# A change to a kernel

A Trainium2 kernel in raw Bass. Each change is traced through the code before it is run; then its result is given, and at the end why.

## The inputs

From the reference program:

~~~python
kernel_name = 'mk_decoder_postln_d1_seqx_r8_c9b5de'
~~~

The reference program's inputs, by name, type and shape:

~~~text
x: float32 [2, 512, 128]
ctx_1024: float32 [2, 32, 128]
L0_attn_Wq: float32 [128, 128]
L0_attn_bq: float32 [128]
L0_attn_Wk: float32 [128, 128]
L0_attn_bk: float32 [128]
L0_attn_Wv: float32 [128, 128]
L0_attn_bv: float32 [128]
L0_attn_Wo: float32 [128, 128]
L0_attn_bo: float32 [128]
L0_attn_rel_key: float32 [256, 8]
L0_xattn_ln_g: float32 [128]
L0_xattn_ln_b: float32 [128]
L0_xattn_Wq: float32 [128, 1024]
L0_xattn_Wkv: float32 [128, 2048]
L0_xattn_Wm: float32 [128, 1024]
L0_xattn_Wo: float32 [1024, 128]
L0_xattn_bo: float32 [128]
L0_ffn_wg: float32 [128, 8]
L0_ffn_W: float32 [8, 128, 128]
L0_ffn_b: float32 [8, 128]
~~~

## The kernel

This version passes the check below. Parts that the changes do not touch are left out, as marked.

~~~python
from contextlib import ExitStack
import concourse.bass as bass
from concourse import mybir
from concourse.alu_op_type import AluOpType as ALU
F32 = mybir.dt.float32
F32R = mybir.dt.float32r
BF16 = mybir.dt.bfloat16
ACT = mybir.ActivationFunctionType
AX = mybir.AxisListType
P = 128
NB, S, E = 2, 512, 128
T = S // P
EPS = 1e-5
NEG = -1e30
H, HD, REL = 16, 8, 256
QI = P // H
GI = 32
GT = GI // QI
G = S // GI
WIN = S - QI
TW = WIN + GI
SCALE_A = HD ** -0.5
def chunks(g):
    return -(-GI * (g + 1) // P)
TR0 = [sum(chunks(k) for k in range(g)) for g in range(G + 1)]
NTR = TR0[G]
assert NTR % 4 == 0
XD, M = 64, 32
NP = 8
KEYS = S + M
KH = KEYS // 2
NU = NP * T
SCALE_B = XD ** -0.5
NE, CAP = 8, NB * S // 8
EXPERT_BANKS = (2, 0, 6)
X2T_BANKS = (0, 5)
TT = NB * T
PREP_1 = (1, 3, 5, 7)
X_PLUS_BO = (10, 14)
SETUP = (9, 11, 13)
WO_0, LN_0, APPLY_0, LN_1, APPLY_1, XN_0 = 17, 18, 20, 21, 23, 24
PIECES_0 = (25, 26, 27, 28)
LNS = ((0, "attention"), (0, "inner"), (1, "attention"), (1, "inner"), (0, "memories"), (1, "memories"))
LN_MORE = 2 * T + 1
LN_BEGIN, LN = 2 * T + 1, 3 * T + 1
N_LOADS_A, N_LOADS_B = 5, 11
OWN = (slice(0, XD), slice(XD, 2 * XD))
OTHER = OWN[::-1]
TOKENS = (slice(0, S), slice(M, KEYS))
MEMORIES = (slice(S, KEYS), slice(0, M))
MEM, Q, K, V = range(4)
Q_REP_PARTS = ((0, slice(0, P)), (0, slice(P, S)), (1, slice(0, S)))
A_PJ, V_PJ, G_PJ = 7, 10, 2
A_Q, A_K = 3, 6
V_MEM = 6
def decoder_layer(nc, x, ctx, wq, bq, wk, bk, wv, bv, wo, bo, rel, ln_g, ln_b, xwq, xwkv, xwm, xwo, xbo,
                  wg, we, be, out):
    with ExitStack() as stack:
        def sb(name, shape, dt=F32):
            return stack.enter_context(nc.sbuf_tensor(name, shape, dt))
        def sem(name):
            return stack.enter_context(nc.semaphore(name))
# ... lines 63 to 65 left out
        before = sb("before", [P, P], BF16)
# ... lines 67 to 110 left out
        q_high = [sb(f"q_high{k}", [P, 2, S], F32R) for k in range(2)]
        q_low = [sb(f"q_low{k}", [P, 2, S], F32R) for k in range(2)]
        k_split = [sb(f"k_split{k}", [P, 2, KEYS], F32R) for k in range(2)]
        q_raw, k_raw = sb("q_raw", [P, S]), sb("k_raw", [P, S])
# ... lines 115 to 132 left out
        q_scratch = nc.dram_tensor("q_scratch", (NB, P, S), F32, kind="Internal").ap()
        bank = stack.enter_context(nc.psum_tensor("bank", [P, 8, 512], F32))
        ld_x, ld_q, ld_rel, ld_a, ld_b = [sem("ld_x0"), sem("ld_x1")], sem("ld_q"), sem("ld_rel"), sem("ld_a"), sem("ld_b")
        ld_pair = [sem("ld_pair0"), sem("ld_pair1")]
# ... lines 137 to 146 left out
        pe_pj, a_pj, v_pj, g_pj = sem("pe_proj"), sem("a_proj"), sem("v_proj"), sem("g_proj")
# ... lines 148 to 156 left out
        passed = {name: sem(f"passed_{name}") for name in ("pool", "pe", "dve")}
        def stand_alone(eng, name):
            eng.sem_inc(passed[name])
        block = stack.enter_context(nc.Block())
        @block.sync
        def _(sp):
# ... lines 163 to 170 left out
            for b in range(NB):
# ... lines 172 to 181 left out
                if b == 0:
# ... lines 183 to 186 left out
                    for n, row in ((1, bo), (2, xbo)):
                        sp.dma_start(bias_rows[:, n, :],
                                     row.rearrange("(a n) -> a n", a=1).broadcast_to([P, E])).then_inc(ld_b, 16)
                    sp.dma_start(bcols[:, 2:3], ln_g.rearrange("(p a) -> p a", a=1)).then_inc(ld_b, 16)
                    sp.dma_start(bcols[:, 3:4], ln_b.rearrange("(p a) -> p a", a=1)).then_inc(ld_b, 16)
# ... lines 192 to 195 left out
            def load_pair(p, k):
                for j, src in enumerate((xwq[:, bass.ds(p * P, P)], xwkv[:, bass.ds(p * P, P)],
                                         xwkv[:, bass.ds(p * P + NP * P, P)], xwm[:, bass.ds(p * P, P)])):
                    sp.dma_start(w_pair[k][:, j, :], src).then_inc(ld_pair[k], 16)
            load_pair(0, 0)
            load_pair(1, 1)
            for b in range(NB):
                with sp.Fori(1 - b, NP // 2) as r:
                    for k in range(2):
                        sp.wait_ge(pe_pj, r * 8 + (b * 4 * NP + 4 * (k - 1)))
                        load_pair(r * 2 + k, k)
            for n in range(NB):
# ... lines 208 to 211 left out
        def _(pool):
            def masked(out, base, mult, pattern, op, fill, n):
                pool.wait_ge(g_const, n)
                pool.affine_select(out=out, in_=out, compare_op=op, fill=fill, base=base, pattern=pattern,
                                   channel_multiplier=mult).then_inc(g_const, 1)
# ... lines 217 to 234 left out
            def build(gg):
                k, b, g = gg % 2, gg // G, gg % G
                if g == 0:
                    pool.wait_ge(a_prep, b + 1)
                if gg >= 2:
                    pool.wait_ge(pe_sa, GT * (gg - 1))
                cols = qT[b][:, GI * g:GI * (g + 1)].unsqueeze(2).broadcast_to([P, GI, H])
                pool.tensor_tensor(q_heads[k][:], cols, head_mask[:].unsqueeze(1).broadcast_to([P, GI, H]),
                                   ALU.mult).then_inc(g_build, 1)
                for n, (row, part) in enumerate(Q_REP_PARTS):
                    if row == b and part.start == GI * g:
                        pool.wait_ge(sc_r[n], 16 * QI)
                if b > 0:
                    pool.wait_ge(g_build, 2 * gg + 1)
                n = QI * HD
                part = slice(n * b, n * (b + 1))
                rep = q_rep[part, :, GI * g:GI * (g + 1)].rearrange("p h (t i) -> p t i h", i=QI)
                pick = head_mask[part, QI * b:QI * (b + 1)].unsqueeze(1).unsqueeze(3).broadcast_to([n, GT, QI, H])
                pool.tensor_tensor(q_pos[k][0:n].rearrange("p (t i) h -> p t i h", i=QI), rep, pick,
                                   ALU.mult).then_inc(g_build, 1)
                if b > 0:
                    pool.wait_ge(g_build, 2 * gg + 2)
            def rsqrt(n):
                pool.wait_ge(v_ln, LN * n + LN_BEGIN)
                pool.tensor_tensor(rstd[:, 0:T], var_eps[:, 0:T], power[:, 0:T], ALU.pow).then_inc(g_pow, 1)
                pool.wait_ge(g_pow, n + 1)
            def normalise(u, i):
                pool.wait_ge(v_rcb, u * 2 + 1)
                stand_alone(pool, "pool")
                row = prob_b[i][:, 0, :]
                pool.tensor_scalar(row, row, stat_b[:, 2, 0:1], 1.0, ALU.mult,
                                   ALU.mult).then_inc(g_nb, 1)
            def add_bias(tile, n):
                pool.tensor_tensor(tile[:], tile[:], bias_rows[:, n:n + 1, :].broadcast_to([P, T, E]),
                                   ALU.add).then_inc(g_bias, 1)
            for gg in range(NB * G):
                if gg in X_PLUS_BO:
                    b = X_PLUS_BO.index(gg)
                    pool.wait_ge(pe_prep, 4 * b + 1)
                    pool.wait_ge(ld_b, 16 * N_LOADS_B)
                    add_bias(x_sb[b], 1)
                if gg == LN_0 + 3:
                    rsqrt(0)
                if gg == LN_1 + 3:
                    rsqrt(1)
                build(gg)
            def split_q(pg, k):
                pool.wait_ge(a_pj, pg * A_PJ + A_Q)
                for h in range(2):
                    if h == 1:
                        pool.wait_ge(g_pj, pg * G_PJ + 1)
                    stand_alone(pool, "pool")
                    pool.tensor_tensor(q_low[k][OWN[h], h, :], q_raw[OWN[h], :], q_high[k][OWN[h], h, :].bitcast(F32),
                                       ALU.subtract).then_inc(g_pj, 1)
                pool.wait_ge(g_pj, pg * G_PJ + 2)
            def unit(pg, k, it, slot=None):
                u = pg * 4 + it
                if slot != NB * NU - 1:
                    normalise(u + 1, 1 - it % 2)
                if it == 1 and (slot is None or slot < NB * NU - T):
                    pool.wait_ge(g_nb, u + 2)
                    split_q(pg + 1, 1 - k)
                if slot in (0, 1):
                    rsqrt(2 + slot)
                if slot == NU:
                    rsqrt(4)
            pool.wait_ge(v_ln, 2 * LN)
            add_bias(x1[0], 2)
            pool.wait_ge(g_bias, 3)
            split_q(0, 0)
            normalise(0, 0)
            for b in range(NB):
                for it in range(T):
                    unit(b * NP, 0, it, b * NU + it)
                with pool.Fori(0, NP // 2 - 1) as r:
                    for k in (1, 0):
                        for it in range(T):
                            unit(r * 2 + (b * NP + 2 - k), k, it)
                for it in range(T):
                    unit(b * NP + NP - 1, 1, it, b * NU + NU - T + it)
            rsqrt(5)
            for t in range(TT):
                part = parts[t % 3]
# ... lines 318 to 327 left out
        def _(act):
            def copy(out, in_, done):
                act.activation(out, in_, ACT.Copy).then_inc(done, 1)
# ... lines 331 to 335 left out
            def less_rel0(out, in_):
                act.activation(out, in_, ACT.Identity, bias=minus_rel0[:], scale=1.0).then_inc(a_set, 1)
# ... lines 338 to 341 left out
            def prep_q(b, n):
                act.wait_ge(pe_prep, 4 * b + 2)
                act.activation(qT[b][:], bank[:, n, :], ACT.Identity, bias=bcols[:, 4:5],
                               scale=SCALE_A).then_inc(a_prep, 1)
            def xn_evac(b):
                act.wait_ge(pe_xn, b + 1)
                act.activation(xnT[b][:], bank[:, 7, :], ACT.Identity, bias=bcols[:, 3:4],
                               scale=bcols[:, 2:3]).then_inc(a_xn, 1)
            def exp_a(gg, t):
                act.wait_ge(v_maxa, GT * gg + t + 1)
                n = GI * (gg % G + 1)
                act.activation(prob_a[gg % 2][:, t, 0:n], bank[:, t, 0:n], ACT.Exp,
                               bias=stat_a[:, 0, gg % 2, t:t + 1], scale=1.0,
                               accum_out=stat_a[:, 1, gg % 2, t:t + 1]).then_inc(a_expa, 1)
            def piece(pg, k, j):
                act.wait_ge(pe_pj, pg * 4 + (j + 1))
                if j == Q:
                    act.activation(q_raw[:], bank[:, 7, :], ACT.Copy, scale=SCALE_B).then_inc(a_pj, 1)
                    for h in range(2):
                        act.activation(q_high[k][OWN[h], h, :], bank[OWN[h], 7, :], ACT.Copy,
                                       scale=SCALE_B).then_inc(a_pj, 1)
                if j == K:
                    copy(k_raw[:], bank[:, 7, :], a_pj)
                    for h in range(2):
                        copy(k_split[k][OWN[h], h, TOKENS[h]], bank[OWN[h], 7, :], a_pj)
                if j == V:
                    copy(v_pair[k][:], bank[:, 7, :].rearrange("p (t n) -> p t n", n=P), a_pj)
            def exp_b(u, h, i):
                act.wait_ge(v_maxb, u * 2 + (h + 1))
                act.activation(prob_b[i][:, h, :].rearrange("p (c n) -> p c n", c=2), bank[:, 2 * h:2 * h + 2, 0:KH],
                               ACT.Exp, bias=stat_b[:, 0, h:h + 1], scale=1.0,
                               accum_out=stat_b[:, 1, h:h + 1]).then_inc(a_expb, 1)
# ... lines 374 to 382 left out
            for gg in range(NB * G):
                if gg == PREP_1[1]:
                    prep_q(1, 7)
                if gg in SETUP:
                    n = SETUP.index(gg)
                    act.wait_ge(pe_set, n + 2)
                    if n < 2:
                        copy(weT[:, 4 * n:4 * n + 4, :], bank[:, 7, :].rearrange("p (e f) -> p e f", f=E), a_set)
                    else:
                        copy(ctxT[:], bank[:, 7, 0:NB * M], a_set)
                if gg == XN_0:
                    act.wait_ge(ld_b, 16 * N_LOADS_B)
                    xn_evac(0)
                if gg in PIECES_0[Q:]:
                    piece(0, 0, PIECES_0.index(gg))
                if gg + 1 < NB * G:
                    exp_a(gg + 1, 0)
                for t in range(GT):
                    if gg + 1 < NB * G and t < GT - 1:
                        exp_a(gg + 1, t + 1)
                    if gg == NB * G - 1 and t < 2:
                        exp_b(0, t, 0)
                    n = gg // G * NTR + TR0[gg % G] + t
# ... lines 406 to 409 left out
            def unit(pg, k, it, slot=None):
                u = pg * 4 + it
                last = slot == NB * NU - 1
                act.wait_ge(pe_trb, u * 2 + 2)
                copy(probT_b[1][:], bank[:, 5, :].rearrange("p (c n) -> p c n", n=P), a_evb)
                if not last:
                    exp_b(u + 1, 0, 1 - it % 2)
                    exp_b(u + 1, 1, 1 - it % 2)
                act.wait_ge(pe_pvb, u + 1)
                p = slot // T % NP if slot is not None else pg - pg_row[0]
                copy(outT_b[:, bass.ds(p, 1), it * P:(it + 1) * P], bank[:, 6, 0:P].unsqueeze(1), a_ob)
                if it != 2 and (slot is None or slot < NB * NU - T):
                    piece(pg + 1, 1 - k, (Q, K, None, V)[it])
                if slot == 3:
                    xn_evac(1)
            pg_row = [0]
            for b in range(NB):
                pg_row[0] = b * NP
                for it in range(T):
                    unit(b * NP, 0, it, b * NU + it)
                with act.Fori(0, NP // 2 - 1) as r:
                    for k in (1, 0):
                        for it in range(T):
                            unit(r * 2 + (b * NP + 2 - k), k, it)
                for it in range(T):
                    unit(b * NP + NP - 1, 1, it, b * NU + NU - T + it)
            for b in range(NB):
                act.wait_ge(pe_m, 2 * b + 1)
                copy(x2T[:, b * S:(b + 1) * S], bank[:, X2T_BANKS[b], :], a_m)
# ... lines 439 to 441 left out
            def scaled_parts(t):
                act.wait_ge(pe_y, t + 1)
                if t >= 3:
                    act.wait_ge(v_fin, 2 * (t - 3) + 1)
                for e in range(4):
                    act.activation(parts[t % 3][:, e, :], bank[:, EXPERT_BANKS[t % 3] + 1, e * E:(e + 1) * E], ACT.Copy,
                                   scale=coef[:, t, 4 + e:5 + e]).then_inc(a_part, 1)
# ... lines 449 to 455 left out
        def _(pe):
            def transpose_to(out, in_, k=P):
                return pe.transpose(out, in_, ident[0:k, 0:k])
            def add_xbo(n):
                return pe.matmul(bank[:, n, :], ones_row[:], xbo_row[:].unsqueeze(1).broadcast_to([1, T, E]),
                                 start=False, stop=True, skip_group_check=True)
# ... lines 462 to 466 left out
            def setup(n):
                if n == 0:
                    pe.wait_ge(ld_b, 16 * N_LOADS_B)
                    pe.wait_ge(v_prep, 6)
                else:
                    pe.wait_ge(a_set, n + 4)
                if n < 2:
                    for e in range(4):
                        last = transpose_to(bank[:, 7, e * E:(e + 1) * E], we_sb[:, 4 * n + e, :])
                else:
                    last = transpose_to(bank[:, 7, 0:NB * M], ctx_sb[:], NB * M)
                last.then_inc(pe_set, 1)
            def prep_x(b):
                pe.wait_ge(ld_x[b], 16)
                for t in range(T):
                    last = transpose_to(bank[:, 7, t * P:(t + 1) * P], x_sb[b][:, t, :])
                last.then_inc(pe_prep, 1)
            def prep(b, j, n):
                if j < 2:
                    pe.matmul(bank[:, n, :], wqkv[:, j, :], xT[:], start=True, stop=True).then_inc(pe_prep, 1)
                else:
                    for t in range(T):
                        last = pe.matmul(bank[:, n, t * E:(t + 1) * E], xT[:, t * P:(t + 1) * P], wqkv[:, 2, :],
                                         start=True, stop=True)
                    last.then_inc(pe_prep, 1)
            def scores_a(gg, t):
                b, g = gg // G, gg % G
                if t == 0:
                    pe.wait_ge(g_build, 2 * (gg + 1))
                if g == 0 and t == 0:
                    pe.wait_ge(v_prep, b * 3 + 2)
                if gg == 0 and t == 0:
                    pe.wait_ge(ld_toep, 16 * QI)
                if gg > 0:
                    pe.wait_ge(a_expa, GT * (gg - 1) + t + 1)
                n = GI * (g + 1)
                q0 = GI * g + QI * t
                tile = slice(QI * t, QI * (t + 1))
                near = max(0, q0 - REL)
                if near:
                    pe.matmul(bank[:, t, 0:near], q_heads[gg % 2][:, tile, :], kT[b][:, 0:near], start=True, stop=True)
                pe.matmul(bank[:, t, near:n], q_heads[gg % 2][:, tile, :], kT[b][:, near:n], start=True, stop=False)
                pe.matmul(bank[:, t, near:n], q_pos[gg % 2][:, tile, :], toep[:, WIN - q0 + near:WIN - q0 + n],
                          start=False, stop=True).then_inc(pe_sa, 1)
            def evacuated(n):
                pe.wait_ge((v_eva, a_eva)[n % 2], n // 2 + 1)
# ... lines 513 to 542 left out
            def wo_a(b):
                pe.wait_ge(v_oa, 2 * G * (b + 1))
                for t in range(T):
                    last = pe.matmul(bank[:, 7, t * E:(t + 1) * E], outT_a[b][:, t * P:(t + 1) * P], wo_sb[:],
                                     start=True, stop=True)
                last.then_inc(pe_wo, 1)
            def xn_transposes(b):
                pe.wait_ge(v_ln, LN * (2 * b + 2))
                for t in range(T):
                    last = transpose_to(bank[:, 7, t * P:(t + 1) * P], x1n[:, t, :])
                last.then_inc(pe_xn, 1)
            def piece(pg, k, row, j, n=7, tiles=range(T)):
                first = isinstance(pg, int) and pg == 0
                if j == MEM:
                    memories = ctxT[:, row * M:(row + 1) * M]
                    pe.wait_ge(ld_pair[k], pg * 32 + (2 - k) * 32)
                    pe.matmul(bank[:, n, 2 * P:2 * P + M], w_pair[k][:, 3, :], memories, start=True, stop=True)
                    pe.matmul(bank[0:M, n, 3 * P:4 * P], memories, w_pair[k][:, 3, :], start=True,
                              stop=True).then_inc(pe_pj, 1)
                if j == Q:
                    if not first:
                        pe.wait_ge(a_pj, pg * A_PJ)
                    pe.matmul(bank[:, n, :], w_pair[k][:, 0, :], xnT[row][:], start=True, stop=True).then_inc(pe_pj, 1)
                if j == K:
                    pe.wait_ge(a_pj, pg * A_PJ + A_Q)
                    pe.matmul(bank[:, n, :], w_pair[k][:, 1, :], xnT[row][:], start=True, stop=True).then_inc(pe_pj, 1)
                if j == V:
                    if tiles[0] == 0:
                        pe.wait_ge(a_pj, pg * A_PJ + A_K)
                    for t in tiles:
                        last = pe.matmul(bank[:, n, t * P:(t + 1) * P], xnT[row][:, t * P:(t + 1) * P],
                                         w_pair[k][:, 2, :], start=True, stop=True)
                    if tiles[-1] == T - 1:
                        last.then_inc(pe_pj, 1)
            def scores_b(pg, k, it, h, u=None):
                if h == 0 and u is not None:
                    pe.wait_ge(a_expb, u * 2 + 1)
                if it == 0 and h == 0:
                    pe.wait_ge(v_pj, pg * V_PJ + V_PJ)
                    pe.wait_ge(g_pj, pg * G_PJ + G_PJ)
                for c in range(2):
                    for q in (q_high, q_low):
                        last = pe.matmul(bank[:, 2 * h + c, 0:KH], q[k][:, h, it * P:(it + 1) * P],
                                         k_split[k][:, h, c * KH:(c + 1) * KH], start=(q is q_high), stop=(q is q_low))
                last.then_inc(pe_sb, 1)
# ... lines 588 to 599 left out
            for gg in range(NB * G):
# ... lines 601 to 616 left out
                if gg == XN_0:
                    xn_transposes(0)
                if gg in PIECES_0:
                    if gg == PIECES_0[0]:
                        pe.wait_ge(a_xn, 1)
                    if gg == PIECES_0[Q]:
                        pe.wait_ge(v_pj, V_MEM)
                    piece(0, 0, 0, PIECES_0.index(gg))
                if gg + 1 < NB * G:
                    scores_a(gg + 1, 0)
                if gg > 0:
                    pv_a(gg - 1, chunks((gg - 1) % G) - 1)
# ... lines 629 to 640 left out
            pv_a(NB * G - 1, chunks(G - 1) - 1)
            def wo_b(pairs, tiles):
                for p in pairs:
                    for t in tiles:
                        pe.matmul(bank[:, 7, t * E:(t + 1) * E], outT_b[:, p, t * P:(t + 1) * P],
                                  xwo_sb[:, p, :], start=(p == 0 and t == 0), stop=False, skip_group_check=True)
            def unit(pg, k, row, it, slot=None):
                u = pg * 4 + it
                def next_scores(h):
                    if it < T - 1:
                        scores_b(pg, k, it + 1, h, u)
                    elif slot != NB * NU - 1:
                        scores_b(pg + 1, 1 - k, 0, h, u)
                next_scores(0)
                for h in range(2):
# ... lines 656 to 665 left out
                    if h == 1 and it == 0 and (slot is None or slot < NB * NU - T):
                        piece(pg + 1, 1 - k, (slot + T) // NU if slot is not None else row, MEM, 6)
                    if h == 1:
                        last = transpose_to(bank[0:2 * M, 6, P:2 * P], prob_b[it % 2][:].rearrange("p h n -> p (h n)")[:, S:S + 2 * M])
                    last.then_inc(pe_trb, 1)
                    if slot == 0 and h == 0:
                        pe.wait_ge(a_pj, A_PJ)
                        wo_a(1)
                    if slot == NU and h == 0:
                        pe.wait_ge(a_pj, (NP + 1) * A_PJ)
                        pe.wait_ge(a_ob, NU)
                        for t in range(T):
                            for p in range(NP):
# ... lines 679 to 682 left out
                if slot == 0:
                    pe.wait_ge(v_za, 2)
                if slot == NU:
                    pe.wait_ge(v_zb, 1)
                if slot is None or slot < NB * NU - T:
                    piece(pg + 1, 1 - k, (slot + T) // NU if slot is not None else row, (Q, K, V, V)[it],
                          tiles=range(2 * it - 4, 2 * it - 2) if it > 1 else ())
                else:
                    if it == 0:
                        pe.wait_ge(a_pj, NB * NP * A_PJ)
                        pe.wait_ge(a_ob, u)
                    wo_b(range(NP - 1), (it, ))
# ... lines 695 to 697 left out
                if it == 0:
                    pe.wait_ge(a_pj, pg * A_PJ + A_PJ)
                    if slot is None or slot < NB * NU - T:
                        pe.wait_ge(v_pj, (pg + 1) * V_PJ + V_MEM)
                pe.matmul(bank[:, 6, 0:P], vm_pair[k][:], probTm[:], start=True, stop=False, skip_group_check=True)
                for c in range(T):
                    for h in range(2):
                        last = pe.matmul(bank[OWN[h], 6, 0:P], v_pair[k][:, c, OWN[h]], probT_b[h][:, c, :],
                                         start=False, stop=(c == T - 1), tile_position=(0, XD * h), skip_group_check=True)
                last.then_inc(pe_pvb, 1)
                if slot == 3:
                    pe.wait_ge(a_pj, 2 * A_PJ)
                    xn_transposes(1)
                    pe.wait_ge(a_xn, 2)
            for b in range(NB):
                for it in range(T):
                    unit(b * NP, 0, b, it, b * NU + it)
                with pe.Fori(0, NP // 2 - 1) as r:
                    for k in (1, 0):
                        for it in range(T):
                            unit(r * 2 + (b * NP + 2 - k), k, b, it)
                for it in range(T):
                    unit(b * NP + NP - 1, 1, b, it, b * NU + NU - T + it)
            pe.wait_ge(a_ob, NB * NU)
            wo_b((NP - 1, ), range(T))
            add_xbo(7).then_inc(pe_wob, 1)
            def experts(t):
                if t >= 3:
                    pe.wait_ge(v_acc, 4 * (t - 2))
                    pe.wait_ge(a_part, 4 * (t - 2))
                for c in range(2):
                    last = pe.matmul(bank[:, EXPERT_BANKS[t % 3] + c, :], x2T[:, t * P:(t + 1) * P],
                                     weT[:, 4 * c:4 * c + 4, :].rearrange("p e f -> p (e f)"), start=True, stop=True)
                last.then_inc(pe_y, 1)
# ... lines 732 to 765 left out
        def _(dve):
            dve.wait_ge(ld_q, 2 * 16)
            dve.tensor_scalar(bcols[:, 4:5], bcols[:, 0:1], SCALE_A, None, ALU.mult).then_inc(v_set, 1)
            dve.wait_ge(g_const, 5)
            dve.tensor_reduce(quad_mask[:], head_mask[:].rearrange("p (c q) -> p q c", q=4), AX.X,
                              ALU.add).then_inc(v_set, 1)
            def prep_x(b):
                dve.wait_ge(pe_prep, b * 4 + 1)
                dve.tensor_copy(xT[:], bank[:, 7, :]).then_inc(v_prep, 1)
            def prep_k(b, n):
                dve.wait_ge(pe_prep, b * 4 + 3)
                if b == 0:
                    dve.wait_ge(ld_a, 16 * N_LOADS_A)
                    dve.tensor_tensor(bcols[:, 5:6], bank[:, 1, 0:1], bcols[:, 1:2], ALU.add).then_inc(v_bias, 1)
                    dve.wait_ge(v_bias, 1)
                dve.tensor_scalar(kT[b][:], bank[:, n, :], bcols[:, 5:6], None, ALU.add).then_inc(v_prep, 1)
            def prep_v(b, n):
                dve.wait_ge(pe_prep, b * 4 + 4)
                dve.tensor_tensor(v_sb[b][:], bank[:, n, :].rearrange("p (t e) -> p t e", e=E),
                                  bias_rows[:, 0:1, :].broadcast_to([P, T, E]), ALU.add).then_inc(v_prep, 1)
            def max_a(gg, t):
                dve.wait_ge(pe_sa, GT * gg + t + 1)
                dve.tensor_reduce(stat_a[:, 0, gg % 2, t:t + 1], bank[:, t, 0:GI * (gg % G + 1)], AX.X, ALU.max,
                                  negate=True).then_inc(v_maxa, 1)
            def normalise_a(gg, t):
                dve.wait_ge(a_expa, GT * gg + t + 1)
                dve.reciprocal(stat_a[:, 2, gg % 2, t:t + 1], stat_a[:, 1, gg % 2, t:t + 1]).then_inc(v_rca, 1)
                dve.wait_ge(v_rca, GT * gg + t + 1)
                row = prob_a[gg % 2][:, t, 0:GI * (gg % G + 1)]
                dve.tensor_scalar(row, row, stat_a[:, 2, gg % 2, t:t + 1], None, ALU.mult).then_inc(v_na, 1)
            def ln_begin(i, src):
                v0 = LN * i
                for t in range(T):
                    dve.bn_stats(stats[:, t, :], src[:, t, :]).then_inc(v_ln, 1)
                for t in range(T):
                    dve.wait_ge(v_ln, v0 + t + 1)
                    dve.bn_aggr(moments[:, t, :], stats[:, t, :]).then_inc(v_ln, 1)
                dve.wait_ge(v_ln, v0 + 2 * T)
                dve.tensor_scalar(var_eps[:, 0:T], moments[:, 0:T, 1], EPS, None, ALU.add).then_inc(v_ln, 1)
            def ln_apply(i, src, out):
                dve.wait_ge(g_pow, i + 1)
                for t in range(T):
                    dve.tensor_scalar(out[:, t, :], src[:, t, :], moments[:, t, 0:1], rstd[:, t:t + 1],
                                      ALU.subtract, ALU.mult).then_inc(v_ln, 1)
                dve.wait_ge(v_ln, LN * (i + 1))
            def row_tiles(tile, b):
                return tile[:, b * T:(b + 1) * T, :]
            def residual_a(b):
                dve.wait_ge(g_bias, b + 1)
                dve.wait_ge(pe_wo, b + 1)
                dve.tensor_tensor(row_tiles(z, b), bank[:, 7, :].rearrange("p (t e) -> p t e", e=E), x_sb[b][:],
                                  ALU.add).then_inc(v_za, 1)
                dve.wait_ge(v_za, b + 1)
            def residual_b(b):
                if b == 0:
                    dve.wait_ge(g_bias, 3)
                dve.wait_ge(pe_wob, b + 1)
                dve.tensor_tensor(row_tiles(z, b), bank[:, 7, :].rearrange("p (t e) -> p t e", e=E), x1[b][:],
                                  ALU.add).then_inc(v_zb, 1)
                dve.wait_ge(v_zb, b + 1)
            def piece(pg, k, j, n=7):
                if j == MEM:
                    dve.wait_ge(pe_pj, pg * 4 + 1)
                    for h in range(2):
                        dve.tensor_copy(k_split[k][OWN[h], h, MEMORIES[h]], bank[OWN[h], n, 2 * P:2 * P + M]).then_inc(v_pj, 1)
                    for h in range(2):
                        dve.tensor_copy(vm_pair[k][M * h:M * (h + 1), OWN[h]],
                                        bank[0:M, n, 3 * P + XD * h:3 * P + XD * (h + 1)]).then_inc(v_pj, 1)
                    dve.wait_ge(v_pj, pg * V_PJ + 2)
                    stand_alone(dve, "dve")
                    for h in range(2):
                        dve.tensor_tensor(k_split[k][OTHER[h], h, MEMORIES[h]], bank[OWN[h], n, 2 * P:2 * P + M],
                                          k_split[k][OWN[h], h, MEMORIES[h]].bitcast(F32), ALU.subtract).then_inc(v_pj, 1)
                if j == Q:
                    dve.wait_ge(a_pj, pg * A_PJ + 1)
                    for h in range(2):
                        dve.tensor_copy(q_high[k][OTHER[h], h, :], q_raw[OWN[h], :]).then_inc(v_pj, 1)
                if j == K:
                    dve.wait_ge(a_pj, pg * A_PJ + A_K)
                    for h in range(2):
                        dve.tensor_tensor(k_split[k][OTHER[h], h, TOKENS[h]], k_raw[OWN[h], :],
                                          k_split[k][OWN[h], h, TOKENS[h]].bitcast(F32), ALU.subtract).then_inc(v_pj, 1)
            def max_b(u, h):
                dve.wait_ge(pe_sb, u * 2 + (h + 1))
                dve.tensor_reduce(stat_b[:, 0, h:h + 1], bank[:, 2 * h:2 * h + 2, 0:KH], AX.XY, ALU.max,
                                  negate=True).then_inc(v_maxb, 1)
            def recip_b(u, h, i):
                dve.wait_ge(a_expb, u * 2 + (h + 1))
                dve.reciprocal(stat_b[:, 2, h:h + 1], stat_b[:, 1, h:h + 1]).then_inc(v_rcb, 1)
                if h == 1:
                    dve.wait_ge(v_rcb, u * 2 + 2)
                    stand_alone(dve, "dve")
                    dve.tensor_scalar(prob_b[i][:, 1, :], prob_b[i][:, 1, :], stat_b[:, 2, 1:2], None, ALU.mult).then_inc(v_nb, 1)
            def take_out(gg):
                b, g = gg // G, gg % G
                dve.wait_ge(pe_pva, gg + 1)
                dve.tensor_tensor(o_masked[:], bank[:, 6, 0:P].rearrange("p (i q) -> p i q", q=4),
                                  quad_mask[:].unsqueeze(1).broadcast_to([P, GI, 4]), ALU.mult).then_inc(v_oa, 1)
                dve.wait_ge(v_oa, 2 * gg + 1)
                dve.tensor_reduce(outT_a[b][:, GI * g:GI * (g + 1)], o_masked[:], AX.X, ALU.add).then_inc(v_oa, 1)
# ... lines 866 to 868 left out
            for k in range(2):
                for h in range(2):
                    dve.memset(q_low[k][OTHER[h], h, :].bitcast(F32), 0.0).then_inc(v_set, 1)
                dve.memset(vm_pair[k][:], 0.0).then_inc(v_set, 1)
            for t in range(GT):
# ... lines 874 to 876 left out
            for gg in range(NB * G):
# ... lines 878 to 892 left out
                if gg == APPLY_1:
                    ln_apply(1, x1[0], x1n)
                if gg == PIECES_0[MEM]:
                    piece(0, 0, MEM)
                if gg in (PIECES_0[Q] + 1, PIECES_0[K] + 1):
                    piece(0, 0, PIECES_0.index(gg - 1))
                if gg + 1 < NB * G:
                    max_a(gg + 1, 0)
                else:
                    max_b(0, 0)
                for t in range(GT):
# ... lines 904 to 919 left out
            def unit(pg, k, it, slot=None):
                u = pg * 4 + it
                last = slot == NB * NU - 1
                projects = slot is None or slot < NB * NU - T
                if not last:
                    max_b(u + 1, 0)
                dve.wait_ge(pe_trb, u * 2 + 1)
                dve.tensor_copy(probT_b[0][:], bank[:, 4, :].rearrange("p (c n) -> p c n", n=P)).then_inc(v_evb, 1)
                if slot == 0:
                    residual_a(1)
                if slot == NU:
                    residual_b(0)
                dve.wait_ge(pe_trb, u * 2 + 2)
                dve.tensor_copy(probTm[:], bank[0:2 * M, 6, P:2 * P]).then_inc(v_evm, 1)
                if projects and it == 0:
                    piece(pg + 1, 1 - k, MEM, 6)
                if not last:
                    max_b(u + 1, 1)
                if projects and it == 2:
                    piece(pg + 1, 1 - k, K)
                if not last:
                    recip_b(u + 1, 0, 1 - it % 2)
                    recip_b(u + 1, 1, 1 - it % 2)
                if projects and it == 1:
                    piece(pg + 1, 1 - k, Q)
                if slot == 0:
                    ln_begin(2, row_tiles(z, 1))
                if slot == 1:
                    ln_apply(2, row_tiles(z, 1), x1[1])
                    ln_begin(3, x1[1])
                if slot == 2:
                    ln_apply(3, x1[1], x1n)
                if slot == NU:
                    ln_begin(4, row_tiles(z, 0))
                if slot == NU + 2:
                    ln_apply(4, row_tiles(z, 0), row_tiles(x2, 0))
            for b in range(NB):
                for it in range(T):
                    unit(b * NP, 0, it, b * NU + it)
                with dve.Fori(0, NP // 2 - 1) as r:
                    for k in (1, 0):
                        for it in range(T):
                            unit(r * 2 + (b * NP + 2 - k), k, it)
                for it in range(T):
                    unit(b * NP + NP - 1, 1, it, b * NU + NU - T + it)
            residual_b(1)
            ln_begin(5, row_tiles(z, 1))
            ln_apply(5, row_tiles(z, 1), row_tiles(x2, 1))
            def step(ins, n):
                ins.then_inc(v_m, 1)
                dve.wait_ge(v_m, n)
            def over_experts(col):
                return tok[:, col, :].unsqueeze(2).broadcast_to([P, TT, NE])
# ... lines 973 to 995 left out
            def accumulate(t, e):
                if e == 0:
                    dve.wait_ge(pe_y, t + 1)
                else:
                    dve.wait_ge(v_acc, 4 * t + e)
                y = bank[:, EXPERT_BANKS[t % 3], e * E:(e + 1) * E]
                dve.scalar_tensor_tensor(out=z[:, t, :], in0=y, scalar=coef[:, t, e:e + 1],
                                         in1=(z if e else x2)[:, t, :], op0=ALU.mult,
                                         op1=ALU.add).then_inc(v_acc, 1)
# ... lines 1005 to 1017 left out
            def last_ln_begin(b):
                for t in range(b * T, (b + 1) * T):
                    dve.wait_ge(v_lnf, t + 1)
                    dve.bn_aggr(moments[:, t, :], stats[:, t, :]).then_inc(v_lnm, 1)
                dve.wait_ge(v_lnm, LN_MORE * b + T)
                dve.tensor_scalar(var_eps[:, b * T:(b + 1) * T], moments[:, b * T:(b + 1) * T, 1], EPS, None,
                                  ALU.add).then_inc(v_lnm, 1)
            def last_ln_apply(b):
                dve.wait_ge(g_powf, b + 1)
                for t in range(b * T, (b + 1) * T):
                    dve.tensor_scalar(y_out[:, t, :], z[:, t, :], moments[:, t, 0:1], rstd[:, t:t + 1],
                                      ALU.subtract, ALU.mult).then_inc(v_lnm, 1)
            for t in range(TT + 1):
                for e in range(4):
# ... lines 1032 to 1041 left out
_INS = ['x', 'ctx_1024', 'L0_attn_Wq', 'L0_attn_bq', 'L0_attn_Wk', 'L0_attn_bk', 'L0_attn_Wv', 'L0_attn_bv',
        'L0_attn_Wo', 'L0_attn_bo', 'L0_attn_rel_key', 'L0_xattn_ln_g', 'L0_xattn_ln_b', 'L0_xattn_Wq',
        'L0_xattn_Wkv', 'L0_xattn_Wm', 'L0_xattn_Wo', 'L0_xattn_bo', 'L0_ffn_wg', 'L0_ffn_W', 'L0_ffn_b']
def kernel(**inputs):
# ... lines 1046 to 1050 left out
    for name in _INS:
        a = np.ascontiguousarray(inputs[name])
        arrays[f"in_{name}"] = a
        args.append(nc.dram_tensor(f"in_{name}", a.shape, mybir.dt.from_np(a.dtype), kind="ExternalInput").ap())
    out = nc.dram_tensor("out_x", (NB, S, E), F32, kind="ExternalOutput").ap()
# ... lines 1056 to 1058 left out
~~~

## The check

Each version is built for the chip and then run in the instruction-level simulator with its race detector on. The run must end, and the outputs must be finite and agree with the reference within bounds. A version can fail by a data race, a semaphore race, a deadlock, NaN or inf, wrong values, a read of memory that it has not written, or a refusal by the build. The simulator fills memory that was never written with NaN and refuses most reads of bytes that still belong to an earlier tile.

## Change 1, to the kernel above

~~~diff
--- before.py
+++ after.py
@@ -27,6 +27,7 @@
 assert NTR % 4 == 0
 XD, M = 64, 32
 NP = 8
+B_LOOPS = 2
 KEYS = S + M
 KH = KEYS // 2
 NU = NP * T
@@ -40,6 +41,7 @@
 SETUP = (9, 11, 13)
 WO_0, LN_0, APPLY_0, LN_1, APPLY_1, XN_0 = 17, 18, 20, 21, 23, 24
 PIECES_0 = (25, 26, 27, 28)
+Q_1 = 29
 LNS = ((0, "attention"), (0, "inner"), (1, "attention"), (1, "inner"), (0, "memories"), (1, "memories"))
 LN_MORE = 2 * T + 1
 LN_BEGIN, LN = 2 * T + 1, 3 * T + 1
@@ -48,9 +50,9 @@
 OTHER = OWN[::-1]
 TOKENS = (slice(0, S), slice(M, KEYS))
 MEMORIES = (slice(S, KEYS), slice(0, M))
-MEM, Q, K, V = range(4)
+Q, MEM, K, V = range(4)
 Q_REP_PARTS = ((0, slice(0, P)), (0, slice(P, S)), (1, slice(0, S)))
-A_PJ, V_PJ, G_PJ = 7, 10, 2
+A_PJ, V_PJ, G_PJ = 7, 8, 4
 A_Q, A_K = 3, 6
 V_MEM = 6
 def decoder_layer(nc, x, ctx, wq, bq, wk, bk, wv, bv, wo, bo, rel, ln_g, ln_b, xwq, xwkv, xwm, xwo, xbo,
@@ -264,6 +266,18 @@
                 row = prob_b[i][:, 0, :]
                 pool.tensor_scalar(row, row, stat_b[:, 2, 0:1], 1.0, ALU.mult,
                                    ALU.mult).then_inc(g_nb, 1)
+            def split(pg, k, j):
+                pool.wait_ge(a_pj, pg * A_PJ + (A_Q if j == Q else A_K))
+                for h in range(2):
+                    if j == K or h == 1:
+                        pool.wait_ge(g_pj, pg * G_PJ + (j + h))
+                    stand_alone(pool, "pool")
+                    if j == Q:
+                        out, raw, high = q_low[k][OWN[h], h, :], q_raw, q_high[k][OWN[h], h, :]
+                    else:
+                        out, raw, high = k_split[k][OTHER[h], h, TOKENS[h]], k_raw, k_split[k][OWN[h], h, TOKENS[h]]
+                    pool.tensor_tensor(out, raw[OWN[h], :], high.bitcast(F32), ALU.subtract).then_inc(g_pj, 1)
+                pool.wait_ge(g_pj, pg * G_PJ + (j + 2))
             def add_bias(tile, n):
                 pool.tensor_tensor(tile[:], tile[:], bias_rows[:, n:n + 1, :].broadcast_to([P, T, E]),
                                    ALU.add).then_inc(g_bias, 1)
@@ -273,27 +287,22 @@
                     pool.wait_ge(pe_prep, 4 * b + 1)
                     pool.wait_ge(ld_b, 16 * N_LOADS_B)
                     add_bias(x_sb[b], 1)
+                if gg == PIECES_0[Q] + 3:
+                    split(0, 0, Q)
+                if gg == PIECES_0[K] + 3:
+                    split(0, 0, K)
                 if gg == LN_0 + 3:
                     rsqrt(0)
                 if gg == LN_1 + 3:
                     rsqrt(1)
                 build(gg)
-            def split_q(pg, k):
-                pool.wait_ge(a_pj, pg * A_PJ + A_Q)
-                for h in range(2):
-                    if h == 1:
-                        pool.wait_ge(g_pj, pg * G_PJ + 1)
-                    stand_alone(pool, "pool")
-                    pool.tensor_tensor(q_low[k][OWN[h], h, :], q_raw[OWN[h], :], q_high[k][OWN[h], h, :].bitcast(F32),
-                                       ALU.subtract).then_inc(g_pj, 1)
-                pool.wait_ge(g_pj, pg * G_PJ + 2)
             def unit(pg, k, it, slot=None):
                 u = pg * 4 + it
                 if slot != NB * NU - 1:
                     normalise(u + 1, 1 - it % 2)
-                if it == 1 and (slot is None or slot < NB * NU - T):
+                if it < 2 and (slot is None or slot < NB * NU - T):
                     pool.wait_ge(g_nb, u + 2)
-                    split_q(pg + 1, 1 - k)
+                    split(pg + 1, 1 - k, (Q, K)[it])
                 if slot in (0, 1):
                     rsqrt(2 + slot)
                 if slot == NU:
@@ -301,17 +310,17 @@
             pool.wait_ge(v_ln, 2 * LN)
             add_bias(x1[0], 2)
             pool.wait_ge(g_bias, 3)
-            split_q(0, 0)
             normalise(0, 0)
             for b in range(NB):
                 for it in range(T):
                     unit(b * NP, 0, it, b * NU + it)
-                with pool.Fori(0, NP // 2 - 1) as r:
+                with pool.Fori(0, B_LOOPS) as r:
                     for k in (1, 0):
                         for it in range(T):
                             unit(r * 2 + (b * NP + 2 - k), k, it)
-                for it in range(T):
-                    unit(b * NP + NP - 1, 1, it, b * NU + NU - T + it)
+                for p in range(2 * B_LOOPS + 1, NP):
+                    for it in range(T):
+                        unit(b * NP + p, p % 2, it, b * NU + p * T + it)
             rsqrt(5)
             for t in range(TT):
                 part = parts[t % 3]
@@ -393,8 +402,12 @@
                 if gg == XN_0:
                     act.wait_ge(ld_b, 16 * N_LOADS_B)
                     xn_evac(0)
-                if gg in PIECES_0[Q:]:
+                if gg in PIECES_0 and gg != PIECES_0[MEM]:
                     piece(0, 0, PIECES_0.index(gg))
+                if gg == Q_1:
+                    act.wait_ge(g_pj, 2)
+                    act.wait_ge(v_pj, V_PJ)
+                    piece(1, 1, Q)
                 if gg + 1 < NB * G:
                     exp_a(gg + 1, 0)
                 for t in range(GT):
@@ -415,24 +428,27 @@
                 if not last:
                     exp_b(u + 1, 0, 1 - it % 2)
                     exp_b(u + 1, 1, 1 - it % 2)
+                if slot == 3:
+                    xn_evac(1)
                 act.wait_ge(pe_pvb, u + 1)
                 p = slot // T % NP if slot is not None else pg - pg_row[0]
                 copy(outT_b[:, bass.ds(p, 1), it * P:(it + 1) * P], bank[:, 6, 0:P].unsqueeze(1), a_ob)
-                if it != 2 and (slot is None or slot < NB * NU - T):
-                    piece(pg + 1, 1 - k, (Q, K, None, V)[it])
-                if slot == 3:
-                    xn_evac(1)
+                if it in (0, 2) and (slot is None or slot < NB * NU - T):
+                    piece(pg + 1, 1 - k, (K, None, V)[it])
+                if it == 3 and (slot is None or slot < NB * NU - 2 * T):
+                    piece(pg + 2, k, Q)
             pg_row = [0]
             for b in range(NB):
                 pg_row[0] = b * NP
                 for it in range(T):
                     unit(b * NP, 0, it, b * NU + it)
-                with act.Fori(0, NP // 2 - 1) as r:
+                with act.Fori(0, B_LOOPS) as r:
                     for k in (1, 0):
                         for it in range(T):
                             unit(r * 2 + (b * NP + 2 - k), k, it)
-                for it in range(T):
-                    unit(b * NP + NP - 1, 1, it, b * NU + NU - T + it)
+                for p in range(2 * B_LOOPS + 1, NP):
+                    for it in range(T):
+                        unit(b * NP + p, p % 2, it, b * NU + p * T + it)
             for b in range(NB):
                 act.wait_ge(pe_m, 2 * b + 1)
                 copy(x2T[:, b * S:(b + 1) * S], bank[:, X2T_BANKS[b], :], a_m)
@@ -555,13 +571,13 @@
                 first = isinstance(pg, int) and pg == 0
                 if j == MEM:
                     memories = ctxT[:, row * M:(row + 1) * M]
-                    pe.wait_ge(ld_pair[k], pg * 32 + (2 - k) * 32)
                     pe.matmul(bank[:, n, 2 * P:2 * P + M], w_pair[k][:, 3, :], memories, start=True, stop=True)
                     pe.matmul(bank[0:M, n, 3 * P:4 * P], memories, w_pair[k][:, 3, :], start=True,
                               stop=True).then_inc(pe_pj, 1)
                 if j == Q:
                     if not first:
                         pe.wait_ge(a_pj, pg * A_PJ)
+                    pe.wait_ge(ld_pair[k], pg * 32 + (2 - k) * 32)
                     pe.matmul(bank[:, n, :], w_pair[k][:, 0, :], xnT[row][:], start=True, stop=True).then_inc(pe_pj, 1)
                 if j == K:
                     pe.wait_ge(a_pj, pg * A_PJ + A_Q)
@@ -619,9 +635,13 @@
                 if gg in PIECES_0:
                     if gg == PIECES_0[0]:
                         pe.wait_ge(a_xn, 1)
-                    if gg == PIECES_0[Q]:
+                    if gg == PIECES_0[MEM]:
+                        pe.wait_ge(a_pj, A_Q)
+                    if gg == PIECES_0[K]:
                         pe.wait_ge(v_pj, V_MEM)
                     piece(0, 0, 0, PIECES_0.index(gg))
+                if gg == Q_1:
+                    piece(1, 1, 0, Q)
                 if gg + 1 < NB * G:
                     scores_a(gg + 1, 0)
                 if gg > 0:
@@ -669,10 +689,10 @@
                         last = transpose_to(bank[0:2 * M, 6, P:2 * P], prob_b[it % 2][:].rearrange("p h n -> p (h n)")[:, S:S + 2 * M])
                     last.then_inc(pe_trb, 1)
                     if slot == 0 and h == 0:
-                        pe.wait_ge(a_pj, A_PJ)
+                        pe.wait_ge(a_pj, A_PJ + A_Q)
                         wo_a(1)
-                    if slot == NU and h == 0:
-                        pe.wait_ge(a_pj, (NP + 1) * A_PJ)
+                    if slot == NU and h == 1:
+                        pe.wait_ge(a_pj, (NP + 1) * A_PJ + A_Q)
                         pe.wait_ge(a_ob, NU)
                         for t in range(T):
                             for p in range(NP):
@@ -684,9 +704,19 @@
                     pe.wait_ge(v_za, 2)
                 if slot == NU:
                     pe.wait_ge(v_zb, 1)
+                def ahead(n):
+                    return row if slot is None else (slot + n * T) // NU
+                def q_of_next():
+                    if it == T - 1 and (slot is None or slot < NB * NU - 2 * T):
+                        piece(pg + 2, k, ahead(2), Q)
+                if slot == 3:
+                    pe.wait_ge(a_pj, 2 * A_PJ)
+                    xn_transposes(1)
+                else:
+                    q_of_next()
                 if slot is None or slot < NB * NU - T:
-                    piece(pg + 1, 1 - k, (slot + T) // NU if slot is not None else row, (Q, K, V, V)[it],
-                          tiles=range(2 * it - 4, 2 * it - 2) if it > 1 else ())
+                    if it < T - 1:
+                        piece(pg + 1, 1 - k, ahead(1), (K, V, V)[it], tiles=range(2 * it - 2, 2 * it) if it else ())
                 else:
                     if it == 0:
                         pe.wait_ge(a_pj, NB * NP * A_PJ)
@@ -706,18 +736,18 @@
                                          start=False, stop=(c == T - 1), tile_position=(0, XD * h), skip_group_check=True)
                 last.then_inc(pe_pvb, 1)
                 if slot == 3:
-                    pe.wait_ge(a_pj, 2 * A_PJ)
-                    xn_transposes(1)
                     pe.wait_ge(a_xn, 2)
+                    q_of_next()
             for b in range(NB):
                 for it in range(T):
                     unit(b * NP, 0, b, it, b * NU + it)
-                with pe.Fori(0, NP // 2 - 1) as r:
+                with pe.Fori(0, B_LOOPS) as r:
                     for k in (1, 0):
                         for it in range(T):
                             unit(r * 2 + (b * NP + 2 - k), k, b, it)
-                for it in range(T):
-                    unit(b * NP + NP - 1, 1, b, it, b * NU + NU - T + it)
+                for p in range(2 * B_LOOPS + 1, NP):
+                    for it in range(T):
+                        unit(b * NP + p, p % 2, b, it, b * NU + p * T + it)
             pe.wait_ge(a_ob, NB * NU)
             wo_b((NP - 1, ), range(T))
             add_xbo(7).then_inc(pe_wob, 1)
@@ -825,7 +855,7 @@
                 dve.wait_ge(v_zb, b + 1)
             def piece(pg, k, j, n=7):
                 if j == MEM:
-                    dve.wait_ge(pe_pj, pg * 4 + 1)
+                    dve.wait_ge(pe_pj, pg * 4 + 2)
                     for h in range(2):
                         dve.tensor_copy(k_split[k][OWN[h], h, MEMORIES[h]], bank[OWN[h], n, 2 * P:2 * P + M]).then_inc(v_pj, 1)
                     for h in range(2):
@@ -840,11 +870,6 @@
                     dve.wait_ge(a_pj, pg * A_PJ + 1)
                     for h in range(2):
                         dve.tensor_copy(q_high[k][OTHER[h], h, :], q_raw[OWN[h], :]).then_inc(v_pj, 1)
-                if j == K:
-                    dve.wait_ge(a_pj, pg * A_PJ + A_K)
-                    for h in range(2):
-                        dve.tensor_tensor(k_split[k][OTHER[h], h, TOKENS[h]], k_raw[OWN[h], :],
-                                          k_split[k][OWN[h], h, TOKENS[h]].bitcast(F32), ALU.subtract).then_inc(v_pj, 1)
             def max_b(u, h):
                 dve.wait_ge(pe_sb, u * 2 + (h + 1))
                 dve.tensor_reduce(stat_b[:, 0, h:h + 1], bank[:, 2 * h:2 * h + 2, 0:KH], AX.XY, ALU.max,
@@ -894,8 +919,7 @@
                     ln_apply(1, x1[0], x1n)
                 if gg == PIECES_0[MEM]:
                     piece(0, 0, MEM)
-                if gg in (PIECES_0[Q] + 1, PIECES_0[K] + 1):
-                    piece(0, 0, PIECES_0.index(gg - 1))
+                    piece(0, 0, Q)
                 if gg + 1 < NB * G:
                     max_a(gg + 1, 0)
                 else:
@@ -935,12 +959,10 @@
                     piece(pg + 1, 1 - k, MEM, 6)
                 if not last:
                     max_b(u + 1, 1)
-                if projects and it == 2:
-                    piece(pg + 1, 1 - k, K)
                 if not last:
                     recip_b(u + 1, 0, 1 - it % 2)
                     recip_b(u + 1, 1, 1 - it % 2)
-                if projects and it == 1:
+                if projects and it == 0:
                     piece(pg + 1, 1 - k, Q)
                 if slot == 0:
                     ln_begin(2, row_tiles(z, 1))
@@ -956,12 +978,13 @@
             for b in range(NB):
                 for it in range(T):
                     unit(b * NP, 0, it, b * NU + it)
-                with dve.Fori(0, NP // 2 - 1) as r:
+                with dve.Fori(0, B_LOOPS) as r:
                     for k in (1, 0):
                         for it in range(T):
                             unit(r * 2 + (b * NP + 2 - k), k, it)
-                for it in range(T):
-                    unit(b * NP + NP - 1, 1, it, b * NU + NU - T + it)
+                for p in range(2 * B_LOOPS + 1, NP):
+                    for it in range(T):
+                        unit(b * NP + p, p % 2, it, b * NU + p * T + it)
             residual_b(1)
             ln_begin(5, row_tiles(z, 1))
             ln_apply(5, row_tiles(z, 1), row_tiles(x2, 1))
~~~

### Trace

1. Hunks in order.
 - Constants: B_LOOPS=2, Q_1=29. Piece order becomes Q=0, MEM=1, K=2, V=3. V_PJ goes 10→8 and G_PJ 2→4; A_PJ=7, A_Q=3, A_K=6 and V_MEM=6 stay.
 - Pool: `split` handles Q and K (q_low, k_split, g_pj). It is called at gg 28 and 30, then in units it 0 and 1. `split_q` and its call for pair 0 go.
 - ACT: Q of pair 1 at gg 29; `xn_evac(1)` before the pvb wait; K at it 0, V at it 2, Q of pg+2 at it 3.
 - PE: the ld_pair wait moves from MEM to Q; Q_1 is added; the waits at slots 0 and NU change, with wo_b moved to h==1. K/V run at it 0..2 and Q of pg+2 at it 3; `xn_transposes(1)` comes before pv.
 - DVE: MEM waits pg*4+2, K is removed, Q moves to it 0.
 - All: Fori has 2 trips, with pairs 5..7 unrolled.

2. Loop cover. In `unit(r * 2 + (b * NP + 2 - k), k, it)`, r=0 gives pairs 1 and 2 and r=1 gives 3 and 4. `range(2 * B_LOOPS + 1, NP)` gives 5, 6, 7 with k=1, 0, 1. Slot for p=5, b=0 is 20..23, so u matches. Inside Fori, `ahead` returns row, and the farthest pair reached is 4+2=6, in the same batch. Pair 6 it 3 (slot 27): (27+8)//32=1, so pair 8 uses xnT[1]. Pair 7: (28+4)//32=1. The rows agree.

3. pe_pj numbering. PE at pair pg issues MEM(pg+1) at it 0 h 1, then K(pg+1), V tiles 0-1 at it 1, V tiles 2-3 at it 2, and Q(pg+2) at it 3. With Q_1 at gg 29 the stream is Q0 MEM0 K0 V0 Q1 MEM1 K1 V1 Q2..., so pair p's increments are 4p+1..4p+4. ACT's `pg * 4 + (j + 1)` and DVE's `pg * 4 + 2` fit. V's increment is at `tiles[-1] == T - 1`, which is range(2,4). Q is issued for slots below 56, so pair 15's Q comes from pair 13; ACT's condition is the same. Total a_pj is 112, matching `NB * NP * A_PJ`.

4. v_pj and g_pj. DVE issues MEM (6) then Q (2), in that order at gg 26 and in unit it 0; total 8 per pair. Pool: Q h=1 waits 4pg+1, end 4pg+2; K h=0 waits 4pg+2, h=1 waits 4pg+3, end 4pg+4. These match G_PJ=4. Each semaphore has one incrementing engine, so no wait is met by a foreign increment.

5. Can ACT overwrite q_raw while DVE or Pool still reads it? Q(pg+2) is written at pair pg it 3; the readers of Q(pg+1) are in pair pg it 0. PE's unit it 3 runs `scores_b(pg + 1, 1 - k, 0, h, u)`, which waits v_pj (pg+1)*8+8 and g_pj (pg+1)*4+4 before `q_of_next`. ACT waits the resulting pe_pj, so the order is transitive. For pair 1, ACT waits g_pj 2 and v_pj 8 directly.

6. q_high[k] and q_low[k] for pg+2 share pair pg's buffer. Its last reader is scores for it 3, issued in unit it 2. Q(pg+2) follows on PE, and the Trainium skill states that matmuls complete in program order. ACT is held by pe_pj; DVE (a_pj +1) and Pool (a_pj +3) follow ACT. Pool reads q_high OWN after all three ACT increments.

7. k_raw and k_split. ACT writes K(pg+1) in pair pg it 0. Pool's earlier read, split K(pg), is fenced by the g_pj wait in scores_b(pg) at it 3 of pair pg-1. Pool writes OTHER/TOKENS only after A_K, hence after PE's K, hence after the old buffer's scores. DVE's memory columns are disjoint from TOKENS. Each region still has a producer after DVE K is removed.

8. Is Pool allowed to write k_split on partitions other than its inputs'? Both inputs start at OWN[h]; the output is at OTHER[h]. The unchanged build for b=1 writes q_pos[0:64] from partitions 64..127 on the same engine. The page on GPSIMD in the Trainium skill warns that Pool instructions are not a barrier between cores; here `j == K or h == 1` waits on the preceding split, and `pool.wait_ge(g_nb, u + 2)` covers normalise. In the gg loop, build with b=1 ends on its own g_build wait. All operands are in SBUF.

9. Bank 7 before slot 0. Q0 is evacuated (a_pj 3) before MEM0 at gg 26; K0 waits v_pj 6 and a_pj 3; V0 waits 6; Q_1 waits a_pj 7. `wo_a(1)` now waits 10 = V0 plus three of Q1. K1 follows `v_za 2`. No overlap.

10. Pool inside the gg loop: can split hold build and deadlock? Split Q before build(28) needs ACT at gg 25; PE needs build(28) only at gg 27. Split K before build(30) needs ACT and PE at gg 27; PE needs build(30) at gg 29. K0 needs DVE at gg 26, whose MEM wait is PE gg 26. No cycle.

11. Slot 3. PE waits a_pj 14 (V1, ACT slot 2), transposes into bank 7, does pv, waits a_xn 2, then Q2. ACT does exp_b(4), xn_evac(1), the pvb wait, the outT copy, then Q2. xn_transposes needs v_ln 4*LN from DVE slot 2, whose rsqrt(3) is in Pool slot 1. That slot's split K needs a_pj 13 from ACT slot 0, available once PE finishes slot 0. No cycle, and had xn_evac not been moved it would still be reachable. Bank 7 is read by ACT before Q2 writes it.

12. Slot 32. Bank 7 holds Q9 from slot 31; the wait is 9*7+3=66, exactly Q9's evacuation. wo_b now follows the pe_trb 2u+2 increment. DVE `residual_b(0)` sits between its two trb waits and needs pe_wob: does PE's h=1 half need anything DVE does later? Lines 656 to 665 are left out; the printed h=1 calls, MEM into bank 6 and the transpose, carry no such wait now that ld_pair is at Q. K9 waits v_zb 1. The outT_b columns are rewritten only after pe_pvb of slot 32, which follows wo_b.

13. Weights. Pair n loads after pe_pj ≥ 4(n-1), which is V(n-2) done in the new order as well. Q is now the first user, and `pg * 32 + (2 - k) * 32` is 64 for pair 1 and 128 for pair 2. MEM, K and V come later on PE.

14. Bank 6. MEM and the probTm transpose keep their places; pv at it 0 waits v_pj (pg+1)*8+6, DVE's six MEM increments. One corner: some a_pj waits used to imply that ACT's copy from bank 6 was done. Old it 3 had no such wait before its transpose, so the order there cannot have come from a_pj; the deciding lines (unit) are left out.

15. Weighing: the riskiest new access is ACT's early write of q_raw and q_high for pg+2, closed by scores_b's waits on v_pj and g_pj ahead of Q on PE. Counts, bank 7 reuse and the batch change all agree. The residue is the unseen unit lines. The forecast is a pass.

Verdict before the run: it passes the check (chance of passing: 85 in 100).

### Result

The version passed the check.

## Why change 1 passed

A near version failed with a data race:

~~~text
RaceCondition: Single-core race (core 0)
READ(q_raw) without proper synchronization with prior op WRITE(q_raw) which is Activation instruction #181, but this READ is only synchronized with Activation instructions through #173.
Prior Instruction I-1305 : ACT Activation wait:S[pe_proj]>=5 out=[dt.float32@q_raw_set:[[512, 128], [1, 512]]] in=[dt.float32@bank_set+3584:[[4096, 128], [1, 512]], 0, 0.125, 0] func=ActivationFunctionType.Copy  update:S[a_proj]++1
Current Instruction I-383 :  PL TensorTensor out=[dt.float32r@q_low0_set:[[1024, 64], [1, 512]]] in=[dt.float32@q_raw_set:[[512, 64], [1, 512]], dt.float32@q_high0_set:[[1024, 64], [1, 512]]] op=AluOpType.subtract  update:S[g_proj]++1
~~~

From that version to this one:

~~~diff
--- before.py
+++ after.py
@@ -267,18 +267,4 @@
                 pool.tensor_scalar(row, row, stat_b[:, 2, 0:1], 1.0, ALU.mult,
                                    ALU.mult).then_inc(g_nb, 1)
-            def add_bias(tile, n):
-                pool.tensor_tensor(tile[:], tile[:], bias_rows[:, n:n + 1, :].broadcast_to([P, T, E]),
-                                   ALU.add).then_inc(g_bias, 1)
-            for gg in range(NB * G):
-                if gg in X_PLUS_BO:
-                    b = X_PLUS_BO.index(gg)
-                    pool.wait_ge(pe_prep, 4 * b + 1)
-                    pool.wait_ge(ld_b, 16 * N_LOADS_B)
-                    add_bias(x_sb[b], 1)
-                if gg == LN_0 + 3:
-                    rsqrt(0)
-                if gg == LN_1 + 3:
-                    rsqrt(1)
-                build(gg)
             def split(pg, k, j):
                 pool.wait_ge(a_pj, pg * A_PJ + (A_Q if j == Q else A_K))
@@ -293,4 +279,22 @@
                     pool.tensor_tensor(out, raw[OWN[h], :], high.bitcast(F32), ALU.subtract).then_inc(g_pj, 1)
                 pool.wait_ge(g_pj, pg * G_PJ + (j + 2))
+            def add_bias(tile, n):
+                pool.tensor_tensor(tile[:], tile[:], bias_rows[:, n:n + 1, :].broadcast_to([P, T, E]),
+                                   ALU.add).then_inc(g_bias, 1)
+            for gg in range(NB * G):
+                if gg in X_PLUS_BO:
+                    b = X_PLUS_BO.index(gg)
+                    pool.wait_ge(pe_prep, 4 * b + 1)
+                    pool.wait_ge(ld_b, 16 * N_LOADS_B)
+                    add_bias(x_sb[b], 1)
+                if gg == PIECES_0[Q] + 3:
+                    split(0, 0, Q)
+                if gg == PIECES_0[K] + 3:
+                    split(0, 0, K)
+                if gg == LN_0 + 3:
+                    rsqrt(0)
+                if gg == LN_1 + 3:
+                    rsqrt(1)
+                build(gg)
             def unit(pg, k, it, slot=None):
                 u = pg * 4 + it
@@ -307,6 +311,4 @@
             add_bias(x1[0], 2)
             pool.wait_ge(g_bias, 3)
-            split(0, 0, Q)
-            split(0, 0, K)
             normalise(0, 0)
             for b in range(NB):
@@ -404,4 +406,6 @@
                     piece(0, 0, PIECES_0.index(gg))
                 if gg == Q_1:
+                    act.wait_ge(g_pj, 2)
+                    act.wait_ge(v_pj, V_PJ)
                     piece(1, 1, Q)
                 if gg + 1 < NB * G:
~~~

The version holds because every early write of `q_raw` waits for the readers of the previous pair's copy. The easiest place to break was pair 1's Q, which ACT now issues at `gg == Q_1`, before the units begin. There, Pool must have finished `split(0, 0, Q)` and DVE its two `q_high` copies for pair 0. `act.wait_ge(g_pj, 2)` and `act.wait_ge(v_pj, V_PJ)` state exactly that: 2 is pair 0's second Q subtraction, 8 its last DVE copy.

The near version lacked both waits and ran `split(0, 0, Q)` only after the gg loop. Its message names an ACT write of `q_raw` waiting `S[pe_proj]>=5`, which is pair 1's Q (1*4+0+1), against a Pool read writing `q_low0`, whose operands fit pair 0's split. Pool was synchronized with ACT through #173 only, not #181: pair 1's Q could overwrite `q_raw` before pair 0's read.

The passing version moves the splits to gg 28 and 30, ahead of those builds, so Pool reaches the first without needing ACT's gg 29. For later pairs, PE's `scores_b` at it 3 waits `v_pj` and `g_pj` before it issues Q of pg+2, and ACT waits for that through `pe_pj`.

On a chip. No chip run of this version is shown, and a pass in the simulator leaves that open.

The trace in hindsight. The forecast was right. Step 5 decided it: "For pair 1, ACT waits g_pj 2 and v_pj 8 directly" names the two waits absent from the near version, and gives the `scores_b` chain for later pairs. Step 10 adds that the moved splits cannot deadlock with `build`; no deadlock occurred. Recounting pe_pj, v_pj, g_pj, and the waits of 10, 14 and 66 on a_pj finds them correct. One remark is false: step 11's "had xn_evac not been moved it would still be reachable". At its old place, the end of ACT's `unit`, `xn_evac(1)` would come after `piece(pg + 2, k, Q)`, which at slot 3 waits for pe_pj 9; PE issues that Q only after `pe.wait_ge(a_xn, 2)`, so the two engines would deadlock. The change itself moves `xn_evac(1)` first, so the forecast is not affected. Steps 12 and 14 rest partly on the left-out lines of PE's unit; the pass settles, for the simulator, the residue on bank 6 and the h==1 move of wo_b.

To carry over. When a producer into a single-buffered tile is moved ahead of the loop whose waits used to fence it, check that its first early issue is ordered, by its own waits or through another engine's, after every reader of the previous contents, on each engine that reads it.
